# A change to a kernel

A Trainium2 kernel in raw Bass. Each change is traced through the code before it is run; then its result is given, and at the end why.

## The inputs

From the reference program:

~~~python
kernel_name = 'mk_conv_attn_hybrid_d2_conv_nhwc128_r4_824e5c'
~~~

The reference program's inputs, by name, type and shape:

~~~text
x: float32 [16, 16, 16, 32]
L0_conv_w_qkv: float32 [32, 384]
L0_conv_w_out: float32 [128, 32]
L0_conv_b_out: float32 [32]
L0_conv_g_ln: float32 [32]
L0_conv_b_ln: float32 [32]
L1_attn_Wq: float32 [32, 32]
L1_attn_Wk: float32 [32, 32]
L1_attn_Wv: float32 [32, 32]
L1_ffn_W: float32 [32, 32]
L1_ffn_V: float32 [32, 32]
L1_ffn_gamma: float32 [32]
L1_ffn_beta: float32 [32]
~~~

## The kernel

This version passes the check below. Parts that the changes do not touch are left out, as marked.

~~~python
from contextlib import ExitStack
import numpy as np
import concourse.bass as bass
from concourse import mybir
ALU = mybir.AluOpType
ACT = mybir.ActivationFunctionType
F32 = mybir.dt.float32
BF16 = mybir.dt.bfloat16
I32 = mybir.dt.int32
AX_X = mybir.AxisListType.X
P = 128
def conv_attn_rnn(nc, x, w_qkv, w_out, b_out, g_ln, b_ln, w_q, w_k, w_v, w_ffn, v_ffn, gamma, beta, out):
    B, HH, WW, C = x.shape
    T = HH * WW
    G = P // C
    R = B // G
    HALVES = T // P
    HEADS = w_out.shape[0] // C
    TW = HALVES * P
    TB = G * HALVES
    ATTN_SCALE = float(C) ** -0.5
    MASKED = -1e30
    EPS = 1e-5
    assert (P, G, R, HALVES, HEADS) == (128, 4, 4, 2, 4)
    STRIDE = 4
    CHUNKS = T // STRIDE
    WARM = 12
    LEAD = -(-WARM // STRIDE)
    STEPS = WARM + STRIDE
    CHAINS = 2
    RPC = R // CHAINS
    KEEP = {"inputs": 6, "input 1": 1, "input 2": 2, "value weights": 2,
            "queries 0": 2, "queries 1": 1, "keys 0": 2, "keys 1": 1,
            "projection 1": 3, "weights 0": 3, "turn 2": 3, "projection 2": 2,
            "second turns": 15, "second turn": 3, "batch statistics": 4, "scan": 9}
    AGREE = 2.0 ** -20
    with ExitStack() as ctx:
        def sb(name, shape, dt=F32):
            return ctx.enter_context(nc.sbuf_tensor(name, shape, dt))
        def sem(name):
            return ctx.enter_context(nc.semaphore(name))
        bank = [ctx.enter_context(nc.psum_tensor(f"bank{i}", [P, 512], F32)) for i in range(8)]
        x_tok = sb("x_tok", [P, HALVES, R, G, C])
        wqk4 = sb("wqk4", [P, 2 * P])
        wqk4_b = sb("wqk4_b", [P, 2 * P], BF16)
        wout_sb = sb("wout_sb", [P, C])
        wout_sum = sb("wout_sum", [P, 1])
        wout_c = sb("wout_c", [P, C])
        wout_bd = sb("wout_bd", [P, HEADS, C])
        wv_t = sb("wv_t", [P, 2, 2, C])
        proj = sb("proj", [P, HEADS, 2 * C + 2])
        brow = sb("brow", [P, C])
        bsum = sb("bsum", [P, 1])
        gln_bc = sb("gln_bc", [P, C])
        bln_bc = sb("bln_bc", [P, C])
        w_raw = sb("w_raw", [C, 3 * P + 5 * C + 2])
        small4 = sb("small4", [P, 5 * C + 2])
        gam4 = small4[:, 5 * C:5 * C + 1]
        bet4 = small4[:, 5 * C + 1:5 * C + 2]
        small_bd = sb("small_bd", [P, 5, G, C])
        wvT_bd = sb("wvT_bd", [P, P])
        wT_bd = sb("wT_bd", [P, P])
        vT_bd = sb("vT_bd", [P, P])
        score_bd = sb("score_bd", [P, P])
        table_in = sb("table_in", [P, 1])
        idle_b = sb("idle_b", [P, 512], BF16)
        ident = sb("ident", [P, P])
        ident_b = sb("ident_b", [P, P], BF16)
        rep_id = sb("rep_id", [C, G, C])
        negid_b = sb("negid_b", [P, P], BF16)
        blockmask = sb("blockmask", [P, HEADS, C])
        groupavg = sb("groupavg", [P, G, C])
        ones_f = sb("ones_f", [P, 1])
        halfneg = sb("halfneg", [P, 8])
        sel32 = sb("sel32", [P, 8, P], BF16)
        sel4 = sb("sel4", [P, G, P], BF16)
        sel8 = sb("sel8", [P, 8, P], BF16)
        mask_ts = sb("mask_ts", [P, P], BF16)
        mask_st = sb("mask_st", [P, P], BF16)
        gn_stats = sb("gn_stats", [P, R, 6])
        gn_mv = sb("gn_mv", [P, R, 2])
        gn_ve = sb("gn_ve", [P, R])
        gn_rs = sb("gn_rs", [P, R])
        xnT = sb("xnT", [P, R, TW])
        xnT_b = sb("xnT_b", [P, R, TW], BF16)
        xn1 = sb("xn1", [P, R, HALVES, G, 2 * C])
        xb = sb("xb", [P, R, G * HALVES, C])
        qmax_b = sb("qmax_b", [P, R, HALVES, G, HEADS], BF16)
        kmax_b = sb("kmax_b", [P, R, G], BF16)
        qshift = sb("qshift", [P, R, P], BF16)
        kshift = sb("kshift", [P, R, P], BF16)
        eqk = sb("eqk", [P, R, G, 512])
        gram = sb("gram", [P, R, 2, P])
        ksum_r = sb("ksum_r", [P, R, G])
        ctxn = sb("ctxn", [P, 2, G, C])
        ctxo = sb("ctxo", [P, R, G, P + HEADS])
        qsum_r = sb("qsum_r", [P, R, G, HALVES * HEADS])
        z4 = sb("z4", [P, R, G * HALVES, HEADS * C])
        z = sb("z", [P, R, G * HALVES, C])
        zg = sb("zg", [P, R, G * HALVES, C])
        sq = sb("sq", [P, 2, R, G * HALVES, C])
        ln_sum = sb("ln_sum", [P, 3, R, G * HALVES])
        ln_mean = sb("ln_mean", [P, 3, R, G * HALVES])
        ln_ve = sb("ln_ve", [P, 3, R, G * HALVES])
        ln_rs = sb("ln_rs", [P, 3, R, G * HALVES])
        ln_sd = sb("ln_sd", [P, R, G * HALVES])
        t1 = sb("t1", [P, R, G * HALVES, C])
        tc = sb("tc", [P, 2, R, G * HALVES, C])
        tn = sb("tn", [P, 2, R, HALVES, G, C])
        tnT = sb("tnT", [P, R, TW])
        tnT_b = sb("tnT_b", [P, R, TW], BF16)
        uT = sb("uT", [P, R, TW])
        uT_b = sb("uT_b", [P, R, TW], BF16)
        v1 = sb("v1", [P, R, HALVES, G, 2 * C])
        smax_b = sb("smax_b", [P, R, HALVES, G], BF16)
        sshift = sb("sshift", [P, R, P], BF16)
        probsT = eqk[:, :, :, 0:3 * P]
        pvT = z4[:].rearrange("p r k c -> p r (k c)")[:, :, 0:2 * TW].rearrange("p r (b t) -> p r b t", b=2)
        psum_r = sb("psum_r", [P, R, G * HALVES])
        attn = sb("attn", [P, R, G * HALVES, C])
        t2 = sb("t2", [P, R, G * HALVES, C])
        tn2T = sb("tn2T", [P, R, TW])
        wxT = sb("wxT", [P, R, TW])
        bn_stats = sb("bn_stats", [P, R, 6])
        bn_mv = sb("bn_mv", [P, 2])
        bn_sc = sb("bn_sc", [P, 8])
        wxn = sb("wxn", [P, STRIDE, R, CHUNKS])
        ys = sb("ys", [P, R, CHUNKS, STRIDE])
        warm = sb("warm", [P, WARM, R, CHUNKS])
        out_tok = sb("out_tok", [P, R, G, HALVES, C])
        diff = sb("diff", [P, R, CHUNKS - 1])
        worst = sb("worst", [P, 2])
        again = sb("again", [1, 1], I32)
        state = sb("state", [P, R, STRIDE])
        s_x = [sem(f"s_x{r}") for r in range(R)]
        s_wraw = sem("s_wraw")
        s_wsmall = sem("s_wsmall")
        s_rep = sem("s_rep")
        s_wqk4 = sem("s_wqk4")
        s_small4 = sem("s_small4")
        s_wout = sem("s_wout")
        s_lnp = sem("s_lnp")
        s_ident = sem("s_ident")
        s_idle = sem("s_idle")
        s_rows = sem("s_rows")
        s_const = sem("s_const")
        s_pool = sem("s_pool")
        s_dve = sem("s_dve")
        s_xT = sem("s_xT")
        s_gnve = sem("s_gnve")
        s_gnrs = sem("s_gnrs")
        s_xnT = sem("s_xnT")
        s_xnTb = sem("s_xnTb")
        s_xnk = sem("s_xnk")
        s_xn1 = sem("s_xn1")
        s_xb = sem("s_xb")
        s_wqkb = sem("s_wqkb")
        s_wprep = sem("s_wprep")
        s_wpe = sem("s_wpe")
        s_wev = sem("s_wev")
        s_maxA = sem("s_maxA")
        s_redA = sem("s_redA")
        s_negA = sem("s_negA")
        s_shA = sem("s_shA")
        s_qk = sem("s_qk")
        s_expA = sem("s_expA")
        s_gram = sem("s_gram")
        s_gramS = sem("s_gramS")
        s_ctx = sem("s_ctx")
        s_ctxS = sem("s_ctxS")
        s_out = sem("s_out")
        s_z4 = sem("s_z4")
        s_z = sem("s_z")
        s_t1 = sem("s_t1")
        s_sqin = [sem(f"s_sqin{n}") for n in range(3)]
        s_sq = [sem(f"s_sq{n}") for n in range(3)]
        s_ve = [sem(f"s_ve{n}") for n in range(3)]
        s_rs = [sem(f"s_rs{n}") for n in range(3)]
        s_sd = sem("s_sd")
        s_tn = [sem(f"s_tn{n}") for n in range(2)]
        s_T = sem("s_T")
        s_tnT = sem("s_tnT")
        s_tnTb = sem("s_tnTb")
        s_u = sem("s_u")
        s_uT = sem("s_uT")
        s_uTb = sem("s_uTb")
        s_v1 = sem("s_v1")
        s_maxB = sem("s_maxB")
        s_redB = sem("s_redB")
        s_negB = sem("s_negB")
        s_shB = sem("s_shB")
        s_st = sem("s_st")
        s_expB = sem("s_expB")
        s_pv = sem("s_pv")
        s_pvT = sem("s_pvT")
        s_pvk = sem("s_pvk")
        s_attn = sem("s_attn")
        s_T2 = sem("s_T2")
        s_tn2T = sem("s_tn2T")
        s_wx = sem("s_wx")
        s_wxS = sem("s_wxS")
        s_bnst = sem("s_bnst")
        s_bnin = sem("s_bnin")
        s_bnsc = sem("s_bnsc")
        s_bnp = sem("s_bnp")
        s_bnve = sem("s_bnve")
        s_bnrs = sem("s_bnrs")
        s_wxn = sem("s_wxn")
        s_pre = [sem(f"s_pre{c}") for c in range(CHAINS)]
        s_y = [sem(f"s_y{c}") for c in range(CHAINS)]
        s_yT = sem("s_yT")
        s_fin = sem("s_fin")
        s_stored = sem("s_stored")
        s_worst = sem("s_worst")
        s_votes = sem("s_votes")
        s_flag = sem("s_flag")
        s_mm = sem("s_mm")
        s_state = sem("s_state")
        s_kept = sem("s_kept")
        def place(s):
            at = (s - WARM) // STRIDE
            return (s - WARM) % STRIDE, at, max(0, -at)
        def step_by_step(engine):
            engine.wait_ge(s_flag, 1)
            return engine.If(engine.value_load(again[0:1, 0:1], min_val=0, max_val=P) > 0)
        xbank = [bank[4], bank[5], bank[6], bank[5]]
        assert R == 4
        tbank = [bank[4], bank[5], bank[5], bank[5]]
        vbank = [bank[7], bank[7], bank[7], bank[5]]
        wbank = [bank[4], bank[4], bank[4], bank[7]]
        def neg_banks(r):
            return (bank[7], bank[7]) if r == 0 else (bank[5], bank[5])
        block = ctx.enter_context(nc.Block())
        @block.sync
        def _(sp):
            def load(r):
                for h in range(HALVES):
                    sp.dma_start(x_tok[:, h, r],
                                 x.rearrange("b (h q) w c -> h (q w) b c", h=HALVES)[h, :, G * r:G * (r + 1)])\
                        .then_inc(s_x[r], 16)
# ... lines 241 to 251 left out
            for n, w in enumerate((gamma, beta)):
                at = 3 * P + 5 * C + n
                sp.dma_start(w_raw[:, at:at + 1], w.rearrange("(c a) -> c a", a=1)).then_inc(s_wsmall, 16)
            def store(time):
                for r in range(R):
                    sp.wait_ge(s_fin, time * R + r + 1)
                    sp.dma_start(out.rearrange("b (h q) w c -> (q w) (b h) c", h=HALVES)[:, TB * r:TB * (r + 1)],
                                 out_tok[:, r].rearrange("p g h c -> p (g h) c")).then_inc(s_stored, 16)
# ... lines 260 to 265 left out
        def _(pool):
            count = [0]
            def link(ins):
                count[0] += 1
                ins.then_inc(s_pool, 1)
                pool.wait_ge(s_pool, count[0])
            def select(t, op, fill, base, pattern, mult=1):
                return pool.affine_select(out=t, in_=t, compare_op=op, fill=fill, base=base,
                                          pattern=pattern, channel_multiplier=mult)
# ... lines 275 to 280 left out
            def gn(r):
                pool.wait_ge(s_gnve, r + 1)
                pool.tensor_tensor(gn_rs[:, r:r + 1], gn_ve[:, r:r + 1], halfneg[:, 0:1], ALU.pow).then_inc(s_gnrs, 1)
            def gn_cast(r):
                pool.wait_ge(s_xnT, r + 1)
                pool.tensor_copy(xnT_b[:, r], xnT[:, r]).then_inc(s_xnTb, 1)
# ... lines 287 to 314 left out
            def heads(r):
                pool.wait_ge(s_z4, G * (r + 1))
                link(pool.tensor_tensor(z4[:, r, :, 0:2 * C], z4[:, r, :, 0:2 * C], z4[:, r, :, 2 * C:4 * C], ALU.add))
                pool.tensor_tensor(z[:, r], z4[:, r, :, 0:C], z4[:, r, :, C:2 * C], ALU.add).then_inc(s_z, 1)
                pool.wait_ge(s_z, r + 1)
                link(pool.tensor_tensor(zg[:, r], z[:, r], gln_bc[:, None, :].broadcast_to([P, 8, C]), ALU.mult))
            def power(n, r):
                pool.wait_ge(s_ve[n], r + 1)
                pool.tensor_tensor(ln_rs[:, n, r], ln_ve[:, n, r], halfneg[:], ALU.pow).then_inc(s_rs[n], 1)
                if n == 0:
                    pool.wait_ge(s_rs[0], r + 1)
                    link(pool.tensor_tensor(zg[:, r], zg[:, r],
                                            ln_rs[:, 0, r][:, :, None].broadcast_to([P, G * HALVES, C]), ALU.mult))
                    pool.tensor_tensor(t1[:, r], zg[:, r], xb[:, r], ALU.add).then_inc(s_t1, 1)
# ... lines 329 to 351 left out
        def _(act):
            def evac(dst, src, ready, n, done):
                act.wait_ge(ready, n)
                act.copy(dst, src).then_inc(done, 1)
            evac(wqk4[:], bank[0][:, 0:2 * P], s_rep, 1, s_wqk4)
            def xn1_out(r):
                evac(xn1[:, r, :, :, 0:C], xbank[r][:, 0:256].rearrange("p (h g c) -> p h g c", h=2, g=G),
                     s_xnk, r + 1, s_xn1)
            def exp_a(r):
                for g in range(G):
                    act.wait_ge(s_qk, r * G + g + 1)
                    act.activation(eqk[:, r, g], bank[g][:], ACT.Exp).then_inc(s_expA, 1)
            def square(n, src, r):
                act.wait_ge(s_sqin[n], r + 1)
                act.activation(sq[:, n % 2, r], src[:, r], ACT.Square).then_inc(s_sq[n], 1)
            def square_z(r):
                act.wait_ge(s_z, r + 1)
                act.activation(sq[:, 0, r], z[:, r], ACT.Square).then_inc(s_sq[0], 1)
            def gram_out(r):
                evac(gram[:, r].rearrange("p b n -> p (b n)"), bank[4][:, 0:2 * P], s_gram, r + 1, s_gramS)
            def turned(r):
                evac(tnT[:, r], tbank[r][:, 0:TW], s_T, r + 1, s_tnT)
                evac(tnT_b[:, r], tbank[r][:, 0:TW], s_T, r + 1, s_tnTb)
            def projected(r):
                evac(uT_b[:, r], bank[6][:, 0:TW], s_u, r + 1, s_uTb)
                evac(uT[:, r], bank[6][:, 0:TW], s_u, r + 1, s_uT)
                evac(v1[:, r, :, :, 0:C], bank[6][:, 256:512].rearrange("p (h g c) -> p h g c", h=2, g=G),
                     s_u, r + 1, s_v1)
            def values_out(r):
                evac(pvT[:, r], vbank[r][:].rearrange("p (b t) -> p b t", b=2), s_pv, 2 * (r + 1), s_pvT)
            def exp_b(r):
                for g in range(G):
                    act.wait_ge(s_st, r * G + g + 1)
                    act.activation(probsT[:, r, g], bank[g][:, 0:3 * P], ACT.Exp).then_inc(s_expB, 1)
            def turned_2(r):
                evac(tn2T[:, r], wbank[r][:, 0:TW], s_T2, r + 1, s_tn2T)
            def ffn_out(r):
                if r == R - 1:
                    act.wait_ge(s_bnst, R)
                evac(wxT[:, r], wbank[r][:, 0:TW], s_wx, r + 1, s_wxS)
            def deviation(r):
                act.wait_ge(s_ve[2], r + 1)
                act.activation(ln_sd[:, r], ln_ve[:, 2, r], ACT.Sqrt).then_inc(s_sd, 1)
            def square_1(r):
                square(1, tc[:, 0], r)
            def square_2(r):
                square(2, tc[:, 1], r)
# ... lines 399 to 449 left out
            for s in range(STEPS):
                m, at, j0 = place(s)
                for c in range(CHAINS):
                    rr = slice(c * RPC, (c + 1) * RPC)
# ... lines 454 to 473 left out
        def _(dve):
            count = [0]
            def link(ins):
                count[0] += 1
                ins.then_inc(s_dve, 1)
                dve.wait_ge(s_dve, count[0])
# ... lines 480 to 491 left out
            def gn_stats_of(r):
                dve.wait_ge(s_xT, r + 1)
                link(dve.bn_stats(gn_stats[:, r], xbank[r][:, 0:TW]))
                link(dve.bn_aggr(gn_mv[:, r], gn_stats[:, r]))
                dve.tensor_scalar(gn_ve[:, r:r + 1], gn_mv[:, r, 1:2], EPS, None, ALU.add).then_inc(s_gnve, 1)
            def gn_apply(r):
                dve.wait_ge(s_gnrs, r + 1)
                dve.tensor_scalar(xnT[:, r], xbank[r][:, 0:TW], gn_mv[:, r, 0:1], gn_rs[:, r:r + 1],
                                  ALU.subtract, ALU.mult).then_inc(s_xnT, 1)
            def weights_1():
# ... lines 502 to 513 left out
                for a in range(2):
                    at = 2 * C * a + C
                    dve.tensor_scalar(proj[at:at + 1, 0, C * a:C * (a + 1)], brow[at:at + 1, :], bsum[at:at + 1, 0:1],
                                      None, ALU.subtract)
                    dve.memset(proj[at:at + 1, :, 2 * C + a:2 * C + a + 1], 1.0)
            def weights_2():
                dve.wait_ge(s_wpe, 1)
                dve.tensor_copy(wv_t[:, :, 0, :], bank[7][:, None, 0:C].broadcast_to([P, 2, C])).then_inc(s_wev, 1)
            def weights_3():
                dve.wait_ge(s_wpe, 2)
                for a in range(2):
                    ins = dve.tensor_copy(proj[2 * C * a:2 * C * a + C, :, C * a:C * (a + 1)],
                                          bank[7][2 * C * a:2 * C * a + C, 0:P].rearrange("p (e c) -> p e c", e=HEADS))
                ins.then_inc(s_wev, 1)
            def weights_4():
                dve.wait_ge(s_small4, 1)
                dve.tensor_tensor(small_bd[:], small4[:, 0:5 * C].rearrange("p (n c) -> p n c", n=5)[:, :, None, :]
                                  .broadcast_to([P, 5, G, C]), blockmask[:, None].broadcast_to([P, 5, G, C]),
                                  ALU.mult).then_inc(s_wprep, 1)
            def weights_5():
                dve.wait_ge(s_wpe, 3)
                dve.tensor_scalar(score_bd[:], bank[7][:, 0:P], ATTN_SCALE, None, ALU.mult)
                dve.tensor_copy(wvT_bd[:], bank[7][:, P:2 * P])
                dve.tensor_copy(wT_bd[:], bank[7][:, 2 * P:3 * P])
                dve.tensor_copy(vT_bd[:], bank[7][:, 3 * P:4 * P]).then_inc(s_wev, 1)
                dve.memset(v1[:, :, :, :, C + 1:], 0.0)
                dve.memset(v1[:, :, :, :, C:C + 1], 1.0)
                dve.memset(warm[:, :, :, 0:LEAD], 0.0).then_inc(s_rows, 1)
            def max_a(r):
                for g in range(G):
                    dve.wait_ge(s_maxA, r * G + g + 1)
                    dve.tensor_reduce(qmax_b[:, r, :, g, :],
                                      bank[g][:, 0:256].rearrange("p (h e d) -> p h e d", h=2, d=C), AX_X, ALU.max)
                    dve.tensor_reduce(kmax_b[:, r, g:g + 1], bank[g][:, 256:512], AX_X, ALU.max).then_inc(s_redA, 1)
            def shift_a(r):
                dve.wait_ge(s_negA, r + 1)
                dve.tensor_copy(qshift[0:32, r], neg_banks(r)[0][0:32, 384:])
                dve.tensor_copy(kshift[0:G, r], neg_banks(r)[1][0:G, 256:384]).then_inc(s_shA, 1)
            def contexts(r):
                m = bank[5][:, 0:2 * (2 * C + 2)].rearrange("p (b n) -> p b n", b=2)
                dve.wait_ge(s_ctx, r + 1)
                link(dve.reciprocal(ksum_r[:, r].rearrange("p (b a) -> p b a", b=2), m[:, :, 2 * C:2 * C + 2]))
                link(dve.tensor_tensor(ctxn[:, r % 2].rearrange("p (b a) c -> p b a c", b=2),
                                       m[:, :, 0:2 * C].rearrange("p b (a c) -> p b a c", a=2),
                                       ksum_r[:, r].rearrange("p (b a) -> p b a", b=2)[:, :, :, None]
                                       .broadcast_to([P, 2, 2, C]), ALU.mult))
                for b in range(2):
                    gs = slice(2 * b, 2 * b + 2)
                    dve.tensor_tensor(ctxo[:, r, gs, 0:P].rearrange("p g (e c) -> p g e c", e=HEADS),
                                      ctxn[:, r % 2, gs, None, :].broadcast_to([P, 2, HEADS, C]),
                                      blockmask[:, None].broadcast_to([P, 2, HEADS, C]), ALU.mult).then_inc(s_ctxS, 1)
            def heads(r, gs):
                for g in gs:
                    dve.wait_ge(s_out, r * G + g + 1)
                    o = bank[(7, 4)[g % 2]][:, 0:264].rearrange("p (h n) -> p h n", h=2)
                    rq = qsum_r[:, r, g].rearrange("p (h e) -> p h e", h=2)
                    link(dve.reciprocal(rq, o[:, :, P:P + HEADS]))
                    dve.tensor_tensor(z4[:, r].rearrange("p (h g) (e c) -> p g h e c", h=2, e=HEADS)[:, g],
                                      o[:, :, 0:P].rearrange("p h (e c) -> p h e c", e=HEADS),
                                      rq[:, :, :, None].broadcast_to([P, 2, HEADS, C]), ALU.mult).then_inc(s_z4, 1)
            def bc(t):
                return t[:, :, None].broadcast_to([P, G * HALVES, C])
            def variance(n, r):
                dve.wait_ge(s_sq[n], r + 1)
                link(dve.tensor_reduce(ln_sum[:, n, r], sq[:, n % 2, r], AX_X, ALU.add))
                dve.tensor_scalar(ln_ve[:, n, r], ln_sum[:, n, r], 1.0 / C, EPS, ALU.mult, ALU.add).then_inc(s_ve[n], 1)
            def center(n, src, r):
                link(dve.tensor_reduce(ln_mean[:, n, r], src[:, r], AX_X, ALU.add))
                link(dve.tensor_scalar(ln_mean[:, n, r], ln_mean[:, n, r], 1.0 / C, None, ALU.mult))
                dve.tensor_tensor(tc[:, n - 1, r], src[:, r], bc(ln_mean[:, n, r]), ALU.subtract).then_inc(s_sqin[n], 1)
            def normalize(n, r):
                if n == 2 and r >= 2:
                    dve.wait_ge(s_sd, r - 1)
                    link(dve.reciprocal(ln_rs[:, n, r], ln_sd[:, r]))
                else:
                    dve.wait_ge(s_rs[n], r + 1)
                dve.tensor_tensor(tn[:, n - 1, r].rearrange("p h g c -> p (h g) c"), tc[:, n - 1, r],
                                  bc(ln_rs[:, n, r]), ALU.mult).then_inc(s_tn[n - 1], 1)
            def gain(r):
                dve.wait_ge(s_t1, r + 1)
                center(1, t1, r)
            def max_b(r):
                for g in range(G):
                    dve.wait_ge(s_maxB, r * G + g + 1)
                    dve.tensor_reduce(smax_b[:, r, 0, g:g + 1], bank[g][:, 0:P], AX_X, ALU.max)
                    dve.tensor_reduce(smax_b[:, r, 1, g:g + 1], bank[g][:, P:3 * P], AX_X, ALU.max).then_inc(s_redB, 1)
            def shift_b(r):
                dve.wait_ge(s_negB, r + 1)
                dve.tensor_copy(sshift[0:8, r], bank[5][0:8, 0:P]).then_inc(s_shB, 1)
            def attend(r):
                dve.wait_ge(s_pvk, r + 1)
                pv = vbank[r][:].rearrange("p (k n) -> p k n", n=2 * C)
                link(dve.reciprocal(psum_r[:, r], pv[:, :, C]))
                dve.tensor_tensor(attn[:, r], pv[:, :, 0:C], bc(psum_r[:, r]), ALU.mult).then_inc(s_attn, 1)
            def add_attention(r):
                dve.wait_ge(s_attn, r + 1)
                link(dve.tensor_tensor(t2[:, r], attn[:, r], t1[:, r], ALU.add))
                center(2, t2, r)
            def wx_stats(r):
                dve.wait_ge(s_wx if r == R - 1 else s_wxS, r + 1)
                dve.bn_stats(bn_stats[:, r], wbank[r][:, 0:TW] if r == R - 1 else wxT[:, r]).then_inc(s_bnst, 1)
            gn_stats_of(0)
            dve.wait_ge(s_wqk4, 1)
            dve.tensor_copy(wqk4_b[:], wqk4[:]).then_inc(s_wqkb, 1)
            gn_apply(0)
            dve.wait_ge(s_xnT, 1)
            dve.tensor_copy(xnT_b[:, 0], xnT[:, 0]).then_inc(s_xnTb, 1)
            gn_stats_of(1)
            gn_apply(1)
            gn_stats_of(2)
            max_a(0)
            weights_2()
            gn_apply(2)
            shift_a(0)
            gn_stats_of(3)
            weights_1()
            gn_apply(3)
            weights_3()
            for r in range(R):
                if r == 3:
                    normalize(1, 0)
                if r >= 1:
                    contexts(r - 1)
                if r == 2:
                    variance(0, 0)
                if r + 1 < R:
                    max_a(r + 1)
                if r == 0:
                    weights_4()
                if r >= 1:
                    heads(r - 1, (0,))
                if r + 1 < R:
                    shift_a(r + 1)
                if r == 0:
                    weights_5()
                if r == 2:
                    gain(0)
                if r >= 1:
                    heads(r - 1, (1,))
                if r == 2:
                    variance(1, 0)
                if r == 3:
                    variance(0, 1)
                if r >= 1:
                    heads(r - 1, (2,))
                if r >= 1:
                    heads(r - 1, (3,))
            max_b(0)
            gain(1)
            shift_b(0)
            variance(1, 1)
            variance(0, 2)
            contexts(3)
            normalize(1, 1)
            heads(3, range(G))
            gain(2)
            max_b(1)
            variance(1, 2)
            shift_b(1)
            normalize(1, 2)
            variance(0, 3)
            gain(3)
            variance(1, 3)
            max_b(2)
            normalize(1, 3)
            attend(0)
            shift_b(2)
            add_attention(0)
            variance(2, 0)
            normalize(2, 0)
            max_b(3)
            attend(1)
            shift_b(3)
            add_attention(1)
            wx_stats(0)
            variance(2, 1)
            normalize(2, 1)
            attend(2)
            add_attention(2)
            attend(3)
            variance(2, 2)
            add_attention(3)
            normalize(2, 2)
            variance(2, 3)
            wx_stats(1)
            normalize(2, 3)
            wx_stats(2)
            wx_stats(3)
            dve.wait_ge(s_bnst, R)
            link(dve.bn_aggr(bn_mv[:], bn_stats[:].rearrange("p r n -> p (r n)")))
            dve.scalar_tensor_tensor(out=bn_mv[:, 1:2], in0=bn_mv[:, 0:1], scalar=bn_mv[:, 0:1], in1=bn_mv[:, 1:2],
                                     op0=ALU.mult, op1=ALU.add).then_inc(s_bnin, 1)
            dve.wait_ge(s_bnp, 1)
            dve.tensor_scalar(bn_sc[:, 2:3], bank[6][:, 0:1], -1.0, None, ALU.mult)
            link(dve.tensor_scalar(bn_sc[:, 3:4], bank[6][:, 1:2], EPS, None, ALU.add))
            dve.scalar_tensor_tensor(out=bn_sc[:, 0:1], in0=bank[6][:, 0:1], scalar=bn_sc[:, 2:3],
                                     in1=bn_sc[:, 3:4], op0=ALU.mult, op1=ALU.add).then_inc(s_bnve, 1)
            dve.wait_ge(s_bnrs, 1)
            link(dve.tensor_tensor(bn_sc[:, 4:5], bn_sc[:, 1:2], gam4, ALU.mult))
            dve.scalar_tensor_tensor(out=bn_sc[:, 6:7], in0=bn_sc[:, 4:5], scalar=bn_sc[:, 2:3], in1=bet4,
                                     op0=ALU.mult, op1=ALU.add).then_inc(s_bnsc, 1)
            dve.wait_ge(s_bnsc, 1)
            dve.wait_ge(s_wxS, R)
            for s in range(1, STRIDE + 1):
                m = place(s)[0]
                dve.tensor_scalar(wxn[:, m], wxT[:].rearrange("p r (j m) -> p m r j", m=STRIDE)[:, m],
                                  bn_sc[:, 4:5], bn_sc[:, 6:7], ALU.mult, ALU.add).then_inc(s_wxn, 1)
            def residual(time):
                for r in range(R):
                    dve.wait_ge(s_yT, time * R + r + 1)
                    dve.tensor_tensor(
                        out_tok[:, r].rearrange("p g h c -> p h g c"),
                        bank[4 + r][:, 0:TW].rearrange("p (h g c) -> p h g c", h=HALVES, g=G),
                        t2[:, r].rearrange("p (h g) c -> p h g c", h=HALVES), ALU.add).then_inc(s_fin, 1)
            dve.memset(state[:, :, STRIDE - 1:], 0.0).then_inc(s_state, 1)
            residual(0)
            link(dve.tensor_tensor(diff[:], warm[:, WARM - 1, :, 1:], ys[:, :, 0:CHUNKS - 1, STRIDE - 1], ALU.subtract))
            link(dve.tensor_tensor(diff[:], diff[:], diff[:], ALU.mult))
            link(dve.tensor_reduce(worst[:, 0:1], diff[:].rearrange("p r j -> p (r j)"), AX_X, ALU.max))
            dve.tensor_scalar(worst[:, 1:2], worst[:, 0:1], AGREE ** 2, None, ALU.is_gt).then_inc(s_worst, 1)
            dve.wait_ge(s_votes, 1)
            dve.tensor_copy(again[:], bank[0][0:1, 0:1]).then_inc(s_flag, 1)
            with step_by_step(dve):
                dve.wait_ge(s_stored, 16 * R)
                residual(1)
        @block.tensor
        def _(pe):
            def rows(t, g):
                return t[C * g:C * (g + 1)]
            def keep_awake(place_of_wait, at=7):
                for _ in range(KEEP[place_of_wait]):
                    pe.matmul(bank[at][:], idle_b[:, 0:P], idle_b[:], start=True, stop=True)
            rep = rep_id[:].rearrange("p g c -> p (g c)")
            def x_in(r):
                pe.wait_ge(s_x[r], 16 * HALVES)
                if r == 3:
                    pe.wait_ge(s_xn1, 2)
                for h in range(HALVES):
                    ins = pe.transpose(xbank[r][:, h * P:(h + 1) * P], x_tok[:, h, r].rearrange("p g c -> p (g c)"),
                                       ident[:])
                ins.then_inc(s_xT, 1)
            def x_back(r):
                pe.wait_ge(s_xnT, r + 1)
                for h in range(HALVES):
                    ins = pe.transpose(xbank[r][:, h * P:(h + 1) * P], xnT[:, r, h * P:(h + 1) * P], ident[:])
                ins.then_inc(s_xnk, 1)
            def value_weights():
                pe.transpose(bank[7][:, 0:C], w_raw[:, 2 * P:3 * P], ident[0:C, 0:C]).then_inc(s_wpe, 1)
            def projection():
                pe.wait_ge(s_wev, 1)
                pe.wait_ge(s_wprep, 1)
                pe.matmul(bank[7][:, 0:P], wv_t[:].rearrange("p a b c -> p (a b c)"), wout_bd[:].rearrange("p h c -> p (h c)"),
                          start=True, stop=True).then_inc(s_wpe, 1)
            def small_rows():
                pe.wait_ge(s_wsmall, 16 * 7)
                pe.wait_ge(s_wev, 2)
                pe.matmul(bank[7][:, 0:5 * C + 2], rep, w_raw[:, 3 * P:], start=True, stop=True).then_inc(s_rep, 1)
            def small_blocks():
                pe.wait_ge(s_wprep, 2)
                bd = [small_bd[:, n].rearrange("p g c -> p (g c)") for n in range(5)]
                pe.matmul(bank[7][:, 0:P], bd[0], bd[1], start=True, stop=True)
                for n in range(3):
                    ins = pe.transpose(bank[7][:, (n + 1) * P:(n + 2) * P], bd[2 + n], ident[:])
                ins.then_inc(s_wpe, 1)
            def max_a(r):
                if r == 0:
                    pe.wait_ge(s_wqkb, 1)
                pe.wait_ge(s_xnTb, r + 1)
                for h in range(HALVES):
                    for g in range(G):
                        if r and h == 0:
                            pe.wait_ge(s_expA, (r - 1) * G + g + 1)
                        pe.matmul(bank[g][:, h * P:(h + 1) * P], rows(xnT_b, g)[:, r, h * P:(h + 1) * P],
                                  rows(wqk4_b, g)[:, 0:P], start=True, stop=True)
                for g in range(G):
                    pe.matmul(bank[g][:, 256:512], rows(wqk4_b, g)[:, P:2 * P], rows(xnT_b, g)[:, r, :],
                              start=True, stop=True).then_inc(s_maxA, 1)
            def neg_a(r):
                if r == 0:
                    pe.wait_ge(s_wev, 1)
                if r == 1:
                    pe.wait_ge(s_xn1, R)
                pe.wait_ge(s_redA, G * (r + 1))
                pe.matmul(neg_banks(r)[0][0:32, 384:], qmax_b[:, r].rearrange("p h g e -> p (h g e)"), negid_b[:],
                          start=True, stop=True)
                pe.matmul(neg_banks(r)[1][0:G, 256:384], kmax_b[:, r], negid_b[:], start=True, stop=True).then_inc(s_negA, 1)
            def queries(r):
                for g in range(G):
                    if r == 0 and g % 2 == 0:
                        pe.wait_ge(s_xn1, 1)
                        keep_awake("queries 0", at=4)
                    if r == 1 and g % 2 == 0:
                        pe.wait_ge(s_xn1, 3)
                        keep_awake("queries 1", at=6)
                    pe.wait_ge(s_redA, r * G + g + 1)
                    pe.matmul(bank[g][:, 0:256], rows(wqk4, g)[:, 0:P], rows(xnT, g)[:, r, :],
                              start=True, stop=True)
            def keys(r, h):
                if r + h <= 1:
                    keep_awake(f"keys {r}", at=(4, 6)[r])
                for g in range(G):
                    pe.matmul(bank[g][:, 256 + h * P:256 + (h + 1) * P], rows(xnT, g)[:, r, h * P:(h + 1) * P],
                              rows(wqk4, g)[:, P:2 * P], start=False, stop=True, skip_group_check=True)
            def shifts_a(r):
                pe.wait_ge(s_shA, r + 1)
                if r == 0:
                    pe.wait_ge(s_const, 1)
                for g in range(G):
                    for h in range(HALVES):
                        pe.matmul(bank[g][:, h * P:(h + 1) * P], sel32[:, h * G + g, :], qshift[:, r],
                                  start=False, stop=True, skip_group_check=True)
                    for h in range(HALVES):
                        ins = pe.matmul(bank[g][:, 256 + h * P:256 + (h + 1) * P], sel4[:, g, :], kshift[:, r],
                                        start=False, stop=True, skip_group_check=True)
                    ins.then_inc(s_qk, 1)
            def grams(r):
                if r == 0:
                    pe.wait_ge(s_xn1, 1)
                if r == R - 1:
                    pe.wait_ge(s_z4, G * r)
                elif r >= 2:
                    pe.wait_ge(s_z4, G * (r - 1))
                for b in range(2):
                    for h in range(HALVES):
                        for a in range(2):
                            g = 2 * b + a
                            if h == 0:
                                pe.wait_ge(s_expA, r * G + g + 1)
                            ins = pe.matmul(bank[4][2 * C * a:2 * C * (a + 1), b * P:(b + 1) * P], xn1[:, r, h, g, :],
                                            eqk[:, r, g, 256 + h * P:256 + (h + 1) * P], start=(h == 0), stop=(h == 1))
                ins.then_inc(s_gram, 1)
            def contexts(r):
                pe.wait_ge(s_gramS, r + 1)
                if r == 0:
                    pe.wait_ge(s_wev, 2)
                n = 2 * C + 2
                for b in range(2):
                    for e in range(HEADS):
                        ins = pe.matmul(bank[5][C * e:C * (e + 1), n * b:n * (b + 1)], gram[:, r, b, C * e:C * (e + 1)],
                                        proj[:, e], start=True, stop=True)
                ins.then_inc(s_ctx, 1)
            def outs(r, gs):
                if r == 0 and gs and gs[0] == 0:
                    pe.wait_ge(s_wev, 3)
                for g in gs:
                    pe.wait_ge(s_ctxS, 2 * r + g // 2 + 1)
                    if r * G + g >= 2:
                        pe.wait_ge(s_z4, r * G + g - 1)
                    if g == 1 and r + 2 < R:
                        pe.wait_ge(s_gramS, r + 2)
                    for h in range(HALVES):
                        ins = pe.matmul(bank[(7, 4)[g % 2]][:, h * 132:(h + 1) * 132], eqk[:, r, g, h * P:(h + 1) * P],
                                        ctxo[:, r, g, :], start=True, stop=True)
                    ins.then_inc(s_out, 1)
            def turn(r):
                if r == 0:
                    pe.wait_ge(s_z4, 2 * G)
                elif r == 1:
                    pe.wait_ge(s_ctxS, 2 * R)
                if r:
                    pe.wait_ge(s_tnTb, r)
                    pe.wait_ge(s_shB, r)
                pe.wait_ge(s_tn[0], r + 1)
                for h in range(HALVES):
                    ins = pe.transpose(tbank[r][:, h * P:(h + 1) * P], tn[:, 0, r, h].rearrange("p g c -> p (g c)"),
                                       ident[:])
                ins.then_inc(s_T, 1)
            def project(r):
                if r:
                    pe.wait_ge(s_v1, r)
                else:
                    pe.wait_ge(s_ctxS, 6)
                pe.wait_ge(s_tnT, r + 1)
                pe.matmul(bank[6][:, 0:TW], score_bd[:], tnT[:, r], start=True, stop=True)
                for h in range(HALVES):
                    ins = pe.matmul(bank[6][:, 256 + h * P:256 + (h + 1) * P], tnT[:, r, h * P:(h + 1) * P],
                                    wvT_bd[:], start=True, stop=True)
                ins.then_inc(s_u, 1)
            def max_b(r):
                if r == 0:
                    pe.wait_ge(s_const, 3)
                pe.wait_ge(s_tnTb, r + 1)
                pe.wait_ge(s_uTb, r + 1)
                if r:
                    pe.wait_ge(s_expB, r * G)
                else:
                    pe.wait_ge(s_expA, R * G)
                for h in range(HALVES):
                    for g in range(G):
                        pe.matmul(bank[g][:, h * P:h * P + (h + 1) * P], rows(uT_b, g)[:, r, h * P:(h + 1) * P],
                                  rows(tnT_b, g)[:, r, 0:(h + 1) * P], start=(h == 0), stop=True,
                                  skip_group_check=(h == 1))
                for g in range(G):
                    for h in range(HALVES):
                        ins = pe.matmul(bank[g][:, 2 * h * P:(2 * h + 1) * P], ident_b[:], mask_ts[:],
                                        start=False, stop=True, skip_group_check=True)
                    ins.then_inc(s_maxB, 1)
            def neg_b(r):
                pe.wait_ge(s_redB, G * (r + 1))
                if r:
                    pe.wait_ge(s_tnTb, r + 1)
                pe.matmul(bank[5][0:8, 0:P], smax_b[:, r].rearrange("p h g -> p (h g)"), negid_b[:],
                          start=True, stop=True).then_inc(s_negB, 1)
            def scores(r, ks):
                if ks == 0:
                    pe.wait_ge(s_uT, r + 1)
                for g in range(G):
                    pe.wait_ge(s_redB, r * G + g + 1)
                    pe.matmul(bank[g][:, 256 * ks:256 * ks + TW - ks * P], rows(tnT, g)[:, r, ks * P:(ks + 1) * P],
                              rows(uT, g)[:, r, ks * P:TW], start=(ks == 0), stop=True,
                              skip_group_check=(ks == 1))
            def masks(r):
                for g in range(G):
                    for ks in range(HALVES):
                        pe.matmul(bank[g][:, 256 * ks:256 * ks + P], ident_b[:], mask_st[:],
                                  start=False, stop=True, skip_group_check=True)
            def shifts_b(r):
                pe.wait_ge(s_shB, r + 1)
                for g in range(G):
                    for ks in range(HALVES):
                        for qs in range(ks, HALVES):
                            at = 256 * ks + (qs - ks) * P
                            ins = pe.matmul(bank[g][:, at:at + P], sel8[:, qs * G + g, :], sshift[:, r],
                                            start=False, stop=True, skip_group_check=True)
                    ins.then_inc(s_st, 1)
            def values(r, b):
                if r == 0:
                    pe.wait_ge(s_z4, G * R)
                elif r < 3:
                    pe.wait_ge(s_attn, r)
                else:
                    pe.wait_ge(s_shB, R)
                pe.wait_ge(s_v1, r + 1)
                for g in (2 * b, 2 * b + 1):
                    pe.wait_ge(s_expB, r * G + g + 1)
                    for ks in range(HALVES):
                        ins = pe.matmul(vbank[r][64 * (g % 2):64 * (g % 2) + 64, b * TW + ks * P:(b + 1) * TW],
                                        v1[:, r, ks, g, :], probsT[:, r, g, 256 * ks:TW + ks * P],
                                        start=(ks == 0), stop=(ks == 1))
                ins.then_inc(s_pv, 1)
            def values_back(r):
                pe.wait_ge(s_pvT, r + 1)
                for h in range(HALVES):
                    for b in range(2):
                        ins = pe.transpose(vbank[r][:, (2 * h + b) * P:(2 * h + b + 1) * P],
                                           pvT[:, r, b, h * P:(h + 1) * P], ident[:])
                ins.then_inc(s_pvk, 1)
            def turn_2(r):
                pe.wait_ge(s_tn[1], r + 1)
                if r == 3:
                    pe.wait_ge(s_attn, 3)
                elif r:
                    pe.wait_ge(s_wxS, r)
                for h in range(HALVES):
                    ins = pe.transpose(wbank[r][:, h * P:(h + 1) * P], tn[:, 1, r, h].rearrange("p g c -> p (g c)"),
                                       ident[:])
                ins.then_inc(s_T2, 1)
            def ffn(r):
                pe.wait_ge(s_tn2T, r + 1)
                pe.matmul(wbank[r][:, 0:TW], wT_bd[:], tn2T[:, r], start=True, stop=True).then_inc(s_wx, 1)
            pe.wait_ge(s_idle, 1)
            keep_awake("inputs")
            pe.wait_ge(s_ident, 2)
            x_in(0)
            pe.wait_ge(s_wraw, 16)
            pe.matmul(bank[0][:, 0:2 * P], rep, w_raw[:, 0:2 * P], start=True, stop=True).then_inc(s_rep, 1)
            x_in(1)
            keep_awake("input 1")
            x_in(2)
            keep_awake("input 2")
            x_back(0)
            pe.wait_ge(s_wqk4, 1)
            max_a(0)
            x_back(1)
            keep_awake("value weights")
            value_weights()
            queries(0)
            neg_a(0)
            x_back(2)
            keys(0, 0)
            x_in(3)
            keys(0, 1)
            shifts_a(0)
            projection()
            for r in range(R):
                if r >= 1:
                    contexts(r - 1)
                if r + 1 < R:
                    max_a(r + 1)
                    if r == 0:
                        x_back(3)
                        small_rows()
                    grams(r)
                    outs(r - 1, (0,) if r else ())
                    queries(r + 1)
                    neg_a(r + 1)
                    outs(r - 1, (1,) if r else ())
                    keys(r + 1, 0)
                    outs(r - 1, (2,) if r else ())
                    if r == 0:
                        small_blocks()
                    keys(r + 1, 1)
                    outs(r - 1, (3,) if r else ())
                    shifts_a(r + 1)
                else:
                    turn(0)
                    outs(r - 1, (0,))
                    pe.wait_ge(s_tnTb, 1)
                    outs(r - 1, (1,))
                    project(0)
                    outs(r - 1, (2, 3))
                    max_b(0)
                    grams(r)
            scores(0, 0)
            neg_b(0)
            scores(0, 1)
            pe.wait_ge(s_v1, 1)
            pe.wait_ge(s_shB, 1)
            contexts(3)
            masks(0)
            shifts_b(0)
            outs(3, (0, 1))
            for r in range(R):
                if r == 0:
                    turn(1)
                    outs(3, (2, 3))
                else:
                    values(r - 1, 0)
                if r == 0:
                    pe.wait_ge(s_v1, 1)
                    keep_awake("projection 1", at=6)
                if r == 1:
                    keep_awake("projection 2", at=4)
                if r + 1 < R:
                    project(r + 1)
                if r == 0:
                    pe.wait_ge(s_expB, G)
                    keep_awake("weights 0", at=3)
                if r >= 1:
                    values(r - 1, 1)
                if r + 1 < R:
                    max_b(r + 1)
                if r == 2:
                    turn_2(0)
                if r == 3:
                    values(3, 0)
                if r >= 1:
                    values_back(r - 1)
                if r == 2:
                    ffn(0)
                if r + 1 < R:
                    scores(r + 1, 0)
                    neg_b(r + 1)
                    scores(r + 1, 1)
                    if r == 0:
                        pe.wait_ge(s_z4, G * R)
                        keep_awake("turn 2", at=7)
                    if r + 2 < R:
                        turn(r + 2)
                    masks(r + 1)
                    shifts_b(r + 1)
            values(3, 1)
            turn_2(1)
            values_back(3)
            ffn(1)
            keep_awake("second turns", at=3)
            for r in range(2, R):
                turn_2(r)
                keep_awake("second turn", at=3)
                ffn(r)
            keep_awake("batch statistics", at=3)
            pe.wait_ge(s_bnin, 1)
            pe.matmul(bank[6][:, 0:2], groupavg[:].rearrange("p g c -> p (g c)"), bn_mv[:],
                      start=True, stop=True).then_inc(s_bnp, 1)
            keep_awake("scan", at=3)
            def part(c, s):
                return bank[2 * c + s % 2][:, 0:RPC * CHUNKS].rearrange("p (r j) -> p r j", r=RPC)
            def inputs(c, s):
                m, at, j0 = place(s)
                if s >= 3:
                    pe.wait_ge(s_y[c], s - 1)
                if s <= STRIDE:
                    pe.wait_ge(s_wxn, s)
                pe.matmul(part(c, s)[:, :, j0:], ident[:], wxn[:, m, c * RPC:(c + 1) * RPC, j0 + at:CHUNKS + at],
                          start=True, stop=False)
            for c in range(CHAINS):
                inputs(c, 1)
            for s in range(1, STEPS):
                j0 = place(s)[2]
                for c in range(CHAINS):
                    rr = slice(c * RPC, (c + 1) * RPC)
                    src = warm[:, s - 1, rr, j0:] if s <= WARM else ys[:, rr, :, s - 1 - WARM]
                    pe.wait_ge(s_y[c], s)
                    pe.matmul(part(c, s)[:, :, j0:], vT_bd[:], src, start=False, stop=True).then_inc(s_pre[c], 1)
                    if s + 1 < STEPS:
                        inputs(c, s + 1)
            def back(time):
                for r in range(R):
                    if time:
                        pe.wait_ge(s_fin, R)
                    else:
                        pe.wait_ge(s_y[r // RPC], STEPS)
                    for h in range(HALVES):
                        js = slice(h * CHUNKS // 2, (h + 1) * CHUNKS // 2)
                        ins = pe.transpose(bank[4 + r][:, h * P:(h + 1) * P],
                                           ys[:, r, js].rearrange("p j m -> p (j m)"), ident[:])
                    ins.then_inc(s_yT, 1)
            back(0)
            pe.wait_ge(s_worst, 1)
            pe.matmul(bank[0][0:1, 0:1], worst[:, 1:2], ones_f[:], start=True, stop=True).then_inc(s_votes, 1)
            with step_by_step(pe):
                with pe.Fori(0, CHUNKS) as j:
                    for m in range(STRIDE):
                        pe.matmul(bank[m % 4][:, 0:R], ident[:], wxn[:, m, :, bass.ds(j, 1)], start=True, stop=False)
                        pe.wait_ge(s_state, j * STRIDE + (m + 1))
                        pe.matmul(bank[m % 4][:, 0:R], vT_bd[:], state[:, :, (m + STRIDE - 1) % STRIDE],
                                  start=False, stop=True).then_inc(s_mm, 1)
                pe.wait_ge(s_kept, CHUNKS + 1)
                back(1)
_INS = ["x", "L0_conv_w_qkv", "L0_conv_w_out", "L0_conv_b_out", "L0_conv_g_ln", "L0_conv_b_ln", "L1_attn_Wq",
        "L1_attn_Wk", "L1_attn_Wv", "L1_ffn_W", "L1_ffn_V", "L1_ffn_gamma", "L1_ffn_beta"]
def kernel(**inputs):
    import concourse.bacc as _bacc
    from concourse.bass_utils import run_bass_kernel_spmd as _run
    nc = _bacc.Bacc("TRN2", target_bir_lowering=False, num_devices=1)
    arrays, args = {}, []
    for name in _INS:
        a = np.ascontiguousarray(inputs[name])
        arrays[f"in_{name}_dram"] = a
        args.append(nc.dram_tensor(f"in_{name}_dram", a.shape, mybir.dt.from_np(a.dtype), kind="ExternalInput").ap())
    shape = np.asarray(inputs["x"]).shape
    args.append(nc.dram_tensor("out_0_dram", shape, F32, kind="ExternalOutput").ap())
    conv_attn_rnn(nc, *args)
    r = _run(nc, [arrays], core_ids=[0])
    return r.results[0]["out_0_dram"]
~~~

## The check

Each version is built for the chip and then run in the instruction-level simulator with its race detector on. The run must end, and the outputs must be finite and agree with the reference within bounds. A version can fail by a data race, a semaphore race, a deadlock, NaN or inf, wrong values, a read of memory that it has not written, or a refusal by the build. The simulator fills memory that was never written with NaN and refuses most reads of bytes that still belong to an earlier tile.

## Change 1, to the kernel above

~~~diff
--- before.py
+++ after.py
@@ -30,8 +30,8 @@
     CHAINS = 2
     RPC = R // CHAINS
     KEEP = {"inputs": 6, "input 1": 1, "input 2": 2, "value weights": 2,
-            "queries 0": 2, "queries 1": 1, "keys 0": 2, "keys 1": 1,
-            "projection 1": 3, "weights 0": 3, "turn 2": 3, "projection 2": 2,
+            "queries 0": 2, "queries 1": 1, "keys 0": 2, "keys 1": 1, "queries": 2, "causal": 4, "scores 0": 3, "scores": 3,
+            "projection 1": 3, "weights 0": 3, "turn 2": 6, "projection 2": 2,
             "second turns": 15, "second turn": 3, "batch statistics": 4, "scan": 9}
     AGREE = 2.0 ** -20
     with ExitStack() as ctx:
@@ -805,6 +805,8 @@
                     if r == 1 and g % 2 == 0:
                         pe.wait_ge(s_xn1, 3)
                         keep_awake("queries 1", at=6)
+                    if r >= 2 and (g == 2 or r == 3 and g == 0):
+                        keep_awake("queries", at=6)
                     pe.wait_ge(s_redA, r * G + g + 1)
                     pe.matmul(bank[g][:, 0:256], rows(wqk4, g)[:, 0:P], rows(xnT, g)[:, r, :],
                               start=True, stop=True)
@@ -1017,6 +1019,7 @@
                     shifts_a(r + 1)
                 else:
                     turn(0)
+                    keep_awake("causal", at=6)
                     outs(r - 1, (0,))
                     pe.wait_ge(s_tnTb, 1)
                     outs(r - 1, (1,))
@@ -1028,6 +1031,7 @@
             neg_b(0)
             scores(0, 1)
             pe.wait_ge(s_v1, 1)
+            keep_awake("scores 0", at=6)
             pe.wait_ge(s_shB, 1)
             contexts(3)
             masks(0)
@@ -1061,6 +1065,8 @@
                     values_back(r - 1)
                 if r == 2:
                     ffn(0)
+                if r < 2:
+                    keep_awake("scores", at=4)
                 if r + 1 < R:
                     scores(r + 1, 0)
                     neg_b(r + 1)
~~~

### Trace

1. Hunks in order.
 - `KEEP` gains "queries": 2, "causal": 4, "scores 0": 3, "scores": 3, and raises "turn 2" from 3 to 6.
 - `queries(r)`: `keep_awake("queries", at=6)` at r=2 (g=2) and r=3 (g=0, 2). Bank 6.
 - After `turn(0)`: "causal", bank 6.
 - After `pe.wait_ge(s_v1, 1)`: "scores 0", bank 6.
 - Last pair loop, r=0 and r=1, before `scores(r + 1, 0)`: "scores", bank 4.
 No semaphore or buffer is added.

2. What one call does: `pe.matmul(bank[at][:], idle_b[:, 0:P], idle_b[:], start=True, stop=True)`. It is a bf16 matmul over 512 fp32 columns, exactly one bank, and legal. It overwrites all 128 partitions of that bank and clears the written-bits there. `idle_b` is covered by `pe.wait_ge(s_idle, 1)` at the head of the PE stream. Each new call is therefore safe only if every earlier reader of that bank is finished and no live sum sits in it.

3. "queries" on bank 6. Its earlier user is `xbank[2]`: DVE reads it in `gn_stats_of(2)` and `gn_apply(2)`, then `x_back(2)` rewrites it after `s_xnT` reaches 3, and ACT's `xn1_out(2)` reads it. Is that last read done? `neg_a(1)` has `pe.wait_ge(s_xn1, R)`, that is 4, and stands in trip r=0; `queries(2)` stands in trip r=1. The read is covered, and bank 6 has no new content before `project(0)`. The open sums of `queries`/`keys` are in banks 0 to 3, so they keep their bits.

4. "causal" on bank 6 at r=3 comes after all of that and before `project(0)`, whose matmuls use `start=True` over columns 0:256 and 256:512. Nothing is lost.

5. "scores 0" on bank 6 comes after `project(0)`. Readers are the three ACT evacuations of `projected(0)`: uT_b, uT, v1. `max_b(0)` waits `s_uTb` 1, `scores(0, 0)` waits `s_uT` 1, and the preceding line waits `s_v1` 1. All three reads are complete, and `project(1)` starts afresh.

6. "turn 2" only repeats matmuls on bank 7, behind the existing `pe.wait_ge(s_z4, G * R)`. The count 6 changes time alone.

7. "scores" on bank 4, trip r=0. Latest writer of bank 4: `outs(3, (2, 3))` in this same trip, g=3, since `bank[(7, 4)[g % 2]]` gives bank 4. Its reader is DVE `heads(3, range(G))`, g=3: `reciprocal(rq, o[:, :, P:P + HEADS])` and the multiply into `z4`, whose increment brings `s_z4` to 16. Does PE see 16 before the new write?
 - `outs(3, 3)` itself waits `s_z4` >= 14, covering only g=1 of row 3.
 - `project(1)`: `s_v1` 1, `s_tnT` 2.
 - "weights 0": `s_expB` 4.
 - `max_b(1)`: `s_tnTb` 2, `s_uTb` 2, `s_expB` 4.
 - Only after the scores and `neg_b(1)` comes `pe.wait_ge(s_z4, G * R)`, too late.

8. Could one of those waits imply 16 indirectly? On DVE the order is `shift_b(0)`, `variance(1, 1)`, `variance(0, 2)`, `contexts(3)`, `normalize(1, 1)`, `heads(3, range(G))`, then `gain(2)`, `max_b(1)`. `s_tnT` and `s_tnTb` 2 hang on `normalize(1, 1)`, ahead of `heads(3)`. `s_expB` 4 hangs on `shift_b(0)`, also ahead. `s_uTb` 2 hangs on `project(1)` and ACT. The next DVE result PE waits for is `s_redB` from `max_b(1)`, in `scores(1, 0)`, after the new call.

9. An ACT detour could close it: `square_z(3)` waits `s_z` 4, which Pool's `heads(3)` raises after `s_z4` 16. That would help only if ACT ran it before `projected(1)`. ACT's call order is among the left-out lines, so it is not decided here; `variance(0, 3)`, its consumer, stands far later on DVE, after `max_b(1)`.

10. Trip r=1 of "scores": the 16 has been waited for, "projection 2" already writes bank 4 there, and `turn_2(0)` first uses `wbank[0]` in trip r=2. No further reader exists.

11. Weighing: in trip r=0 a PE write covers bank 4 with no printed order against the DVE read of row 3, group 3. The Trainium skill's PSUM page says a PE write and a VectorE access to one bank and quadrant together is a collision that hardware does not arbitrate. Overwritten sums would also corrupt `z4`, but the unordered pair is met first. The forecast is a data race on bank 4, with the unseen ACT order as the remaining doubt.

Verdict before the run: it fails with a data race (chance of passing: 13 in 100).

### Result

The version failed with a data race.

~~~text
PsumBankConflict: PSUM bank conflict (core 0): PE WRITE(bank4) and the earlier DVE READ(bank4) both use PSUM bank 4, partitions 0-31, and nothing orders them: the earlier instruction is DVE instruction #168 and engine PE is only synchronized with DVE instructions through #164.
Prior Instruction I-871 : DVE TensorTensor wait:S[s_dve]>=47 out=[dt.float32@z4_set+3456:[[4096, 128], [512, 2], [1, 128]]] in=[dt.float32@bank4_set:[[512, 128], [132, 2], [1, 128]], dt.float32@qsum_r_set+120:[[128, 128], [1, 8], [0, 32]]] op=AluOpType.mult  update:S[s_z4]++1
Current Instruction I-1643 :  PE Matmult out=[dt.float32@bank4_set:[[512, 128], [1, 512]]] in=[dt.bfloat16@idle_b_set:[[512, 128], [1, 512]], dt.bfloat16@idle_b_set:[[512, 128], [1, 128]]] start_tensor_calc=True stop_tensor_calc=True tile_size=(128, 128) tile_position=(0, 0) 
~~~

## Trying a fix

Step 7 found this fault: DVE #168 is the `s_z4` multiply of row 3, group 3, and #164 that of group 1, two instructions per group, so PE stands at `s_z4` 14. The Matmult reading `idle_b` is "scores" on bank 4. It needs an already released bank.

~~~diff
--- before.py
+++ after.py
@@ -1067,5 +1067,5 @@
                     ffn(0)
                 if r < 2:
-                    keep_awake("scores", at=4)
+                    keep_awake("scores", at=5)
                 if r + 1 < R:
                     scores(r + 1, 0)
~~~

In both trips, PE has already waited for every reader of bank 5: DVE `contexts(3)` by `s_ctxS` 8, both evacuations of `turned(r + 1)` by `s_tnT` and `s_tnTb`, and `shift_b(r)` by `s_shB`. The later `neg_b(r + 1)` starts afresh, and values enter bank 5 only for row 3. No wait or count changes. The other new calls, on banks 6 and 7, recount as covered, leaving only a small risk of a hidden second fault. Chance of passing: 94 in 100.

The patched version passed the check.

The run confirms in the simulator that bank 5 is a free target in both trips; the patched version was not run on a chip. The patch cures the fault, keeps every filler matmul and adds no wait. The cause's "needs an already released bank" is too strong: a PE wait for `s_z4` 16 placed before the call would also order it.

## Why change 1 failed

The Trainium skill's PSUM page gives the rule: a TensorE write and a VectorE read on one bank and quadrant must be ordered, as hardware does not arbitrate. Before the change, the next write to bank 4 after `outs(3, (2, 3))` was "projection 2" in trip r=1, behind `pe.wait_ge(s_z4, G * R)`. A chip would be exposed to the collision error or to wrong values in `z4`; not run.

The trace in hindsight. The forecast was right. Step 7 decided it, by following bank 4 to its last reader and comparing that reader's own increment with the waits on PE. Step 9 left a doubt that rested on left-out lines, whether ACT's order carried `s_z4` 16 to PE by way of `square_z(3)`; the message settles it. The closings of steps 3 to 6 agree with the patched version, which keeps those calls and passes in the simulator. Step 10 concerns a call that the patch moved to bank 5, so the run does not test it.

To carry over. When filler matmuls that only keep TensorE busy are added into a PSUM bank, find each earlier access that another engine makes to that bank and quadrant, and check that the waits already issued on PE order the new write after it, directly or by way of another engine. A wait for an earlier group's increment does not cover a later group's read.
